# Attention phase: the ScalarE completion counter for the exponent parts, and the accumulation flags of the residual matmuls in the skip product

A Trainium2 kernel in raw Bass, reviewed for correctness before it was run.

## The reference

~~~python
import numpy as np
import jax
import jax.numpy as jnp
def _softmax(x, axis=-1):
    return jax.nn.softmax(x, axis=axis)
def _gelu(x):
    return jax.nn.gelu(x, approximate=True)
def _silu(x):
    return jax.nn.silu(x)
def _sigmoid(x):
    return jax.nn.sigmoid(x)
def _layernorm(x, axis=-1, eps=1e-05):
    m = jnp.mean(x, axis=axis, keepdims=True)
    v = jnp.var(x, axis=axis, keepdims=True)
    return (x - m) / jnp.sqrt(v + eps)
def _scatter_add(tgt, idx, src, axis=0):
    return tgt.at[idx].add(src)
def _segment_sum(src, seg, n):
    return jax.ops.segment_sum(src, seg, n)
kernel_name = 'mk_gnn_preln_d4_gnn_r32_1d6e05'
def setup_inputs(seed: int=0):
    np.random.seed(seed)
    _w = jnp.asarray
    def _rec_inputs():
        import jax
        import jax.numpy as jnp
        _gk = jax.random.key(seed)
        x = -0.000202 + 1 * jax.random.normal(jax.random.fold_in(_gk, 1), (50000, 128), jnp.float32)
        src = jax.random.randint(jax.random.fold_in(_gk, 2), (25000,), 0, 50000, jnp.int32)
        dst = jax.random.randint(jax.random.fold_in(_gk, 3), (25000,), 0, 50000, jnp.int32)
        _o = jnp.argsort(dst, stable=True)
        src = src[_o]
        dst = dst[_o]
        edge_type_16 = jax.random.randint(jax.random.fold_in(_gk, 12), (25000,), 0, 16, jnp.int32)
        return (x, src, dst, edge_type_16)
    x, src, dst, edge_type_16 = _rec_inputs()
    def _L0_gnn_setup():
        import jax, jax.numpy as jnp
        import numpy as np
        N = 50000
        E = 25000
        D = 128
        H = 4
        Dh = D // H
        def _transformer_conv(x, src, dst, qw, qb, kw, kb, vw, vb, sw, sb):
            n = x.shape[0]
            q = (x @ qw + qb).reshape(n, H, Dh)
            k = (x @ kw + kb).reshape(n, H, Dh)
            v = (x @ vw + vb).reshape(n, H, Dh)
            logits = jnp.einsum('ehd,ehd->eh', q[dst], k[src]) / jnp.sqrt(jnp.float32(Dh))
            m = jax.ops.segment_max(logits, dst, num_segments=n)
            e = jnp.exp(logits - m[dst])
            s = jax.ops.segment_sum(e, dst, num_segments=n)
            alpha = e / (s[dst] + 1e-16)
            msg = v[src] * alpha[:, :, None]
            out = jax.ops.segment_sum(msg, dst, num_segments=n)
            out = out.reshape(n, H * Dh)
            return out + x @ sw + sb
        key = jax.random.key(seed)
        ks = jax.random.split(key, 12)
        inp = {'x': jax.random.normal(ks[0], (N, D), jnp.float32), 'edge_index': jax.random.randint(ks[1], (2, E), 0, N, dtype=jnp.int64)}
        i = 2
        for l in range(2):
            for nm in ('q', 'k', 'v', 's'):
                inp[f'{nm}_w{l}'] = jax.random.normal(ks[i], (D, D), jnp.float32) / np.float32(np.sqrt(D))
                inp[f'{nm}_b{l}'] = jnp.zeros((D,), jnp.float32)
            i += 1
        return inp
    _L0_gnn_all = _L0_gnn_setup()
    _L0_gnn_in = {k: v for k, v in _L0_gnn_all.items() if k in ('q_w0', 'q_b0', 'k_w0', 'k_b0', 'v_w0', 'v_b0', 's_w0', 's_b0', 'q_w1', 'q_b1', 'k_w1', 'k_b1', 'v_w1', 'v_b1', 's_w1', 's_b1')}
    del _L0_gnn_all
    def _L1_gnn_setup():
        import jax, jax.numpy as jnp
        import numpy as np
        N = 3125
        E = 50000
        D_IN, D_HID, D_OUT = (128, 256, 128)
        def _sage_conv(x, src, dst, W_l, b_l, W_r, num_nodes):
            msg = x[src]
            agg = jax.ops.segment_sum(msg, dst, num_segments=num_nodes)
            deg = jax.ops.segment_sum(jnp.ones((src.shape[0],), x.dtype), dst, num_segments=num_nodes)
            agg = agg / jnp.maximum(deg, 1.0)[:, None]
            return agg @ W_l + b_l + x @ W_r
        key = jax.random.key(seed)
        ks = jax.random.split(key, 8)
        x = jax.random.normal(ks[0], (N, D_IN), dtype=jnp.float32)
        edge_index = jax.random.randint(ks[1], (2, E), 0, N, dtype=jnp.int64)
        s0 = 1.0 / np.sqrt(D_IN)
        s1 = 1.0 / np.sqrt(D_HID)
        Wl0 = jax.random.uniform(ks[2], (D_IN, D_HID), jnp.float32, -s0, s0)
        bl0 = jnp.zeros((D_HID,), jnp.float32)
        Wr0 = jax.random.uniform(ks[3], (D_IN, D_HID), jnp.float32, -s0, s0)
        Wl1 = jax.random.uniform(ks[4], (D_HID, D_OUT), jnp.float32, -s1, s1)
        bl1 = jnp.zeros((D_OUT,), jnp.float32)
        Wr1 = jax.random.uniform(ks[5], (D_HID, D_OUT), jnp.float32, -s1, s1)
        return {'x': x, 'edge_index': edge_index, 'Wl0': Wl0, 'bl0': bl0, 'Wr0': Wr0, 'Wl1': Wl1, 'bl1': bl1, 'Wr1': Wr1}
    _L1_gnn_all = _L1_gnn_setup()
    _L1_gnn_in = {k: v for k, v in _L1_gnn_all.items() if k in ('Wl0', 'bl0', 'Wr0', 'Wl1', 'bl1', 'Wr1')}
    del _L1_gnn_all
    def _L2_gnn_setup():
        import jax, jax.numpy as jnp
        import numpy as np
        N_NODES = 3125
        N_EDGES = 50000
        N_FEAT = 128
        HIDDEN = 128
        N_CLASSES = 128
        N_RATES = 16
        EMBED = 64
        def gcn_conv(x, edge_index, W, b):
            n = x.shape[0]
            src, dst = (edge_index[0], edge_index[1])
            h = x @ W
            deg = jax.ops.segment_sum(jnp.ones(src.shape[0], dtype=h.dtype), dst, num_segments=n) + 1.0
            dinv = jax.lax.rsqrt(deg)
            norm = dinv[src] * dinv[dst]
            agg = jax.ops.segment_sum(h[src] * norm[:, None], dst, num_segments=n)
            agg = agg + h * (dinv * dinv)[:, None]
            return agg + b
        key = jax.random.key(seed)
        ks = jax.random.split(key, 12)
        graph = jax.random.normal(ks[0], (N_NODES, N_FEAT), dtype=jnp.float32)
        edge_index = jax.random.randint(ks[1], (2, N_EDGES), 0, N_NODES, dtype=jnp.int64)
        rates = jax.random.normal(ks[2], (N_RATES,), dtype=jnp.float32)
        s = lambda fan_in: 1.0 / np.sqrt(fan_in)
        W1 = jax.random.normal(ks[3], (N_FEAT, HIDDEN), dtype=jnp.float32) * s(N_FEAT)
        b1 = jnp.zeros((HIDDEN,), dtype=jnp.float32)
        W2 = jax.random.normal(ks[4], (2 * HIDDEN, N_CLASSES), dtype=jnp.float32) * s(2 * HIDDEN)
        b2 = jnp.zeros((N_CLASSES,), dtype=jnp.float32)
        e1_w = jax.random.normal(ks[5], (N_RATES, EMBED), dtype=jnp.float32) * s(N_RATES)
        e1_b = jax.random.normal(ks[6], (EMBED,), dtype=jnp.float32) * s(N_RATES)
        e2_w = jax.random.normal(ks[7], (EMBED, HIDDEN), dtype=jnp.float32) * s(EMBED)
        e2_b = jax.random.normal(ks[8], (HIDDEN,), dtype=jnp.float32) * s(EMBED)
        return {'graph': graph, 'edge_index': edge_index, 'rates': rates, 'W1': W1, 'b1': b1, 'W2': W2, 'b2': b2, 'e1_w': e1_w, 'e1_b': e1_b, 'e2_w': e2_w, 'e2_b': e2_b}
    _L2_gnn_all = _L2_gnn_setup()
    _L2_gnn_in = {k: v for k, v in _L2_gnn_all.items() if k in ('rates', 'W1', 'b1', 'W2', 'b2', 'e1_w', 'e1_b', 'e2_w', 'e2_b')}
    del _L2_gnn_all
    def _L3_gnn_setup():
        import jax, jax.numpy as jnp
        import numpy as np
        N_NODES = 3125
        N_EDGES = 18750
        D_IN = 128
        D_OUT = 128
        N_REL = 16
        N_BASES = 8
        key = jax.random.key(seed)
        ks = jax.random.split(key, 6)
        x = jax.random.normal(ks[0], (N_NODES, D_IN), dtype=jnp.float32)
        edge_index = jax.random.randint(ks[1], (2, N_EDGES), 0, N_NODES, dtype=jnp.int64)
        edge_type = jax.random.randint(ks[2], (N_EDGES,), 0, N_REL, dtype=jnp.int64)
        b_lim = float(np.sqrt(6.0 / (D_IN + D_OUT)))
        c_lim = float(np.sqrt(6.0 / (N_REL + N_BASES)))
        w_lim = float(np.sqrt(6.0 / (D_IN + D_OUT)))
        bases = jax.random.uniform(ks[3], (N_BASES, D_IN, D_OUT), jnp.float32, -b_lim, b_lim)
        coefficients = jax.random.uniform(ks[4], (N_REL, N_BASES), jnp.float32, -c_lim, c_lim)
        w_self = jax.random.uniform(ks[5], (D_OUT, D_IN), jnp.float32, -w_lim, w_lim)
        return {'x': x, 'edge_index': edge_index, 'edge_type': edge_type, 'bases': bases, 'coefficients': coefficients, 'w_self': w_self}
    _L3_gnn_all = _L3_gnn_setup()
    _L3_gnn_in = {k: v for k, v in _L3_gnn_all.items() if k in ('bases', 'coefficients', 'w_self')}
    del _L3_gnn_all
    return {'x': x, 'src': src, 'dst': dst, 'edge_type_16': edge_type_16, 'L0_gnn_q_w0': _L0_gnn_in['q_w0'], 'L0_gnn_q_b0': _L0_gnn_in['q_b0'], 'L0_gnn_k_w0': _L0_gnn_in['k_w0'], 'L0_gnn_k_b0': _L0_gnn_in['k_b0'], 'L0_gnn_v_w0': _L0_gnn_in['v_w0'], 'L0_gnn_v_b0': _L0_gnn_in['v_b0'], 'L0_gnn_s_w0': _L0_gnn_in['s_w0'], 'L0_gnn_s_b0': _L0_gnn_in['s_b0'], 'L0_gnn_q_w1': _L0_gnn_in['q_w1'], 'L0_gnn_q_b1': _L0_gnn_in['q_b1'], 'L0_gnn_k_w1': _L0_gnn_in['k_w1'], 'L0_gnn_k_b1': _L0_gnn_in['k_b1'], 'L0_gnn_v_w1': _L0_gnn_in['v_w1'], 'L0_gnn_v_b1': _L0_gnn_in['v_b1'], 'L0_gnn_s_w1': _L0_gnn_in['s_w1'], 'L0_gnn_s_b1': _L0_gnn_in['s_b1'], 'L1_gnn_Wl0': _L1_gnn_in['Wl0'], 'L1_gnn_bl0': _L1_gnn_in['bl0'], 'L1_gnn_Wr0': _L1_gnn_in['Wr0'], 'L1_gnn_Wl1': _L1_gnn_in['Wl1'], 'L1_gnn_bl1': _L1_gnn_in['bl1'], 'L1_gnn_Wr1': _L1_gnn_in['Wr1'], 'L2_gnn_rates': _L2_gnn_in['rates'], 'L2_gnn_W1': _L2_gnn_in['W1'], 'L2_gnn_b1': _L2_gnn_in['b1'], 'L2_gnn_W2': _L2_gnn_in['W2'], 'L2_gnn_b2': _L2_gnn_in['b2'], 'L2_gnn_e1_w': _L2_gnn_in['e1_w'], 'L2_gnn_e1_b': _L2_gnn_in['e1_b'], 'L2_gnn_e2_w': _L2_gnn_in['e2_w'], 'L2_gnn_e2_b': _L2_gnn_in['e2_b'], 'L3_gnn_bases': _L3_gnn_in['bases'], 'L3_gnn_coefficients': _L3_gnn_in['coefficients'], 'L3_gnn_w_self': _L3_gnn_in['w_self']}
def reference(x, src, dst, edge_type_16, L0_gnn_q_w0, L0_gnn_q_b0, L0_gnn_k_w0, L0_gnn_k_b0, L0_gnn_v_w0, L0_gnn_v_b0, L0_gnn_s_w0, L0_gnn_s_b0, L0_gnn_q_w1, L0_gnn_q_b1, L0_gnn_k_w1, L0_gnn_k_b1, L0_gnn_v_w1, L0_gnn_v_b1, L0_gnn_s_w1, L0_gnn_s_b1, L1_gnn_Wl0, L1_gnn_bl0, L1_gnn_Wr0, L1_gnn_Wl1, L1_gnn_bl1, L1_gnn_Wr1, L2_gnn_rates, L2_gnn_W1, L2_gnn_b1, L2_gnn_W2, L2_gnn_b2, L2_gnn_e1_w, L2_gnn_e1_b, L2_gnn_e2_w, L2_gnn_e2_b, L3_gnn_bases, L3_gnn_coefficients, L3_gnn_w_self):
    import jax
    import jax.numpy as jnp
    def _L0_gnn_ref(x, edge_index, q_w0, q_b0, k_w0, k_b0, v_w0, v_b0, s_w0, s_b0, q_w1, q_b1, k_w1, k_b1, v_w1, v_b1, s_w1, s_b1):
        import jax, jax.numpy as jnp
        import numpy as np
        N = 50000
        E = 25000
        D = 128
        H = 4
        Dh = D // H
        def _transformer_conv(x, src, dst, qw, qb, kw, kb, vw, vb, sw, sb):
            n = x.shape[0]
            q = (x @ qw + qb).reshape(n, H, Dh)
            k = (x @ kw + kb).reshape(n, H, Dh)
            v = (x @ vw + vb).reshape(n, H, Dh)
            logits = jnp.einsum('ehd,ehd->eh', q[dst], k[src]) / jnp.sqrt(jnp.float32(Dh))
            m = jax.ops.segment_max(logits, dst, num_segments=n)
            e = jnp.exp(logits - m[dst])
            s = jax.ops.segment_sum(e, dst, num_segments=n)
            alpha = e / (s[dst] + 1e-16)
            msg = v[src] * alpha[:, :, None]
            out = jax.ops.segment_sum(msg, dst, num_segments=n)
            out = out.reshape(n, H * Dh)
            return out + x @ sw + sb
        src, dst = (edge_index[0], edge_index[1])
        h = _transformer_conv(x, src, dst, q_w0, q_b0, k_w0, k_b0, v_w0, v_b0, s_w0, s_b0)
        h = jax.nn.relu(h)
        h = _transformer_conv(h, src, dst, q_w1, q_b1, k_w1, k_b1, v_w1, v_b1, s_w1, s_b1)
        return h
    def _L1_gnn_ref(x, edge_index, Wl0, bl0, Wr0, Wl1, bl1, Wr1):
        import jax, jax.numpy as jnp
        import numpy as np
        N = 3125
        E = 50000
        D_IN, D_HID, D_OUT = (128, 256, 128)
        def _sage_conv(x, src, dst, W_l, b_l, W_r, num_nodes):
            msg = x[src]
            agg = jax.ops.segment_sum(msg, dst, num_segments=num_nodes)
            deg = jax.ops.segment_sum(jnp.ones((src.shape[0],), x.dtype), dst, num_segments=num_nodes)
            agg = agg / jnp.maximum(deg, 1.0)[:, None]
            return agg @ W_l + b_l + x @ W_r
        src, dst = (edge_index[0], edge_index[1])
        n = x.shape[0]
        h = _sage_conv(x, src, dst, Wl0, bl0, Wr0, n)
        h = jax.nn.relu(h)
        out = _sage_conv(h, src, dst, Wl1, bl1, Wr1, n)
        return out
    def _L2_gnn_ref(graph, edge_index, rates, W1, b1, W2, b2, e1_w, e1_b, e2_w, e2_b):
        import jax, jax.numpy as jnp
        import numpy as np
        N_NODES = 3125
        N_EDGES = 50000
        N_FEAT = 128
        HIDDEN = 128
        N_CLASSES = 128
        N_RATES = 16
        EMBED = 64
        def gcn_conv(x, edge_index, W, b):
            n = x.shape[0]
            src, dst = (edge_index[0], edge_index[1])
            h = x @ W
            deg = jax.ops.segment_sum(jnp.ones(src.shape[0], dtype=h.dtype), dst, num_segments=n) + 1.0
            dinv = jax.lax.rsqrt(deg)
            norm = dinv[src] * dinv[dst]
            agg = jax.ops.segment_sum(h[src] * norm[:, None], dst, num_segments=n)
            agg = agg + h * (dinv * dinv)[:, None]
            return agg + b
        h = jax.nn.relu(gcn_conv(graph, edge_index, W1, b1))
        r = jnp.maximum(rates @ e1_w + e1_b, 0.0) @ e2_w + e2_b
        n = h.shape[0]
        h = jnp.concatenate([h, jnp.broadcast_to(r, (n, r.shape[0]))], axis=1)
        return gcn_conv(h, edge_index, W2, b2)
    def _L3_gnn_ref(x, edge_index, edge_type, bases, coefficients, w_self):
        import jax, jax.numpy as jnp
        import numpy as np
        N_NODES = 3125
        N_EDGES = 18750
        D_IN = 128
        D_OUT = 128
        N_REL = 16
        N_BASES = 8
        out = x @ w_self.T
        weights = jnp.einsum('rb,bio->rio', coefficients, bases)
        row, col = (edge_index[0], edge_index[1])
        xc = x[col]
        n_rel = weights.shape[0]
        msg = jnp.zeros((xc.shape[0], w_self.shape[0]), dtype=x.dtype)
        for r in range(n_rel):
            sel = (edge_type == r)[:, None]
            msg = msg + jnp.where(sel, xc @ weights[r], jnp.zeros((), x.dtype))
        out = out.at[row].add(msg)
        return out
    edge_index = jnp.stack([src, dst])
    h = jnp.maximum(_layernorm(x, axis=-1), 0.0)
    x = x + _L0_gnn_ref(h, edge_index, L0_gnn_q_w0, L0_gnn_q_b0, L0_gnn_k_w0, L0_gnn_k_b0, L0_gnn_v_w0, L0_gnn_v_b0, L0_gnn_s_w0, L0_gnn_s_b0, L0_gnn_q_w1, L0_gnn_q_b1, L0_gnn_k_w1, L0_gnn_k_b1, L0_gnn_v_w1, L0_gnn_v_b1, L0_gnn_s_w1, L0_gnn_s_b1)
    h = jnp.maximum(_layernorm(x, axis=-1), 0.0)
    x = x + _L1_gnn_ref(h, edge_index, L1_gnn_Wl0, L1_gnn_bl0, L1_gnn_Wr0, L1_gnn_Wl1, L1_gnn_bl1, L1_gnn_Wr1)
    h = jnp.maximum(_layernorm(x, axis=-1), 0.0)
    x = x + _L2_gnn_ref(h, edge_index, L2_gnn_rates, L2_gnn_W1, L2_gnn_b1, L2_gnn_W2, L2_gnn_b2, L2_gnn_e1_w, L2_gnn_e1_b, L2_gnn_e2_w, L2_gnn_e2_b)
    h = jnp.maximum(_layernorm(x, axis=-1), 0.0)
    x = x + _L3_gnn_ref(h, edge_index, edge_type_16, L3_gnn_bases, L3_gnn_coefficients, L3_gnn_w_self)
    return x
_drawn_inputs = setup_inputs
def setup_inputs(seed=0):
    import zlib
    import numpy as np
    out = dict(_drawn_inputs(seed))
    spreads = {'L0_gnn_q_b0': (0.0, 2.0),
     'L0_gnn_k_b0': (0.0, 2.0),
     'L0_gnn_v_b0': (0.0, 0.1),
     'L0_gnn_s_b0': (0.0, 0.1),
     'L0_gnn_q_b1': (0.0, 2.0),
     'L0_gnn_k_b1': (0.0, 2.0),
     'L0_gnn_v_b1': (0.0, 0.1),
     'L0_gnn_s_b1': (0.0, 0.1),
     'L1_gnn_bl0': (0.0, 0.1),
     'L1_gnn_bl1': (0.0, 0.1),
     'L2_gnn_b1': (0.0, 0.1),
     'L2_gnn_b2': (0.0, 0.1)}
    factors = {'L0_gnn_q_w0': 2.765, 'L0_gnn_k_w0': 2.828, 'L0_gnn_k_w1': 2.702}
    for name, (base, spread) in spreads.items():
        noise = np.random.default_rng([zlib.crc32(name.encode()), seed]).standard_normal(out[name].shape)
        drawn = base * np.exp(spread * noise) if base else spread * noise
        out[name] = jnp.asarray(drawn.astype(out[name].dtype))
    for name, factor in factors.items():
        out[name] = (out[name] * factor).astype(out[name].dtype)
    return out
~~~

## The kernel before

This version failed with a data race:

~~~text
RaceCondition: Single-core race (core 0)
READ(attend0_over0) without proper synchronization with prior op WRITE(attend0_over0) which is Activation instruction #2404, but this READ is only synchronized with Activation instructions through #2401.
Prior Instruction I-8280 : ACT Activation wait:S[attend0_ahead_ready0]>=R[Activation_Activation_walk_fori_8229_i_snap_8232] out=[dt.float32@attend0_over0_set:[[512, 128], [1, 512]]] in=[dt.float32@attend0_ahead0_set:[[512, 128], [1, 512]], 0, 1, 0] func=ActivationFunctionType.Relu  update:S[attend0_parts_ready0]++1
Current Instruction I-8283 : ACT Activation wait:S[attend0_parts_ready0]>=R[Activation_Activation_walk_fori_8229_i_snap_8232] out=[dt.float32@attend0_keep0_set:[[512, 128], [1, 512]]] in=[dt.float32@attend0_over0_set:[[512, 128], [1, 512]], 0, -1, 0] func=ActivationFunctionType.Exp 
~~~

Parts that the change does not touch are left out, as marked.

~~~python
from contextlib import ExitStack
import concourse.bass as bass
from concourse import mybir
F32 = mybir.dt.float32
I32 = mybir.dt.int32
BF16 = mybir.dt.bfloat16
ALU = mybir.AluOpType
ACT = mybir.ActivationFunctionType
N = 50000
E = 25000
D = 128
P = 128
T = 4
GROUP = T * P
CHAINS = 4
NG = -(-E // GROUP)
SLOTS = NG * GROUP
ROWS = SLOTS + N
NT = 2 * T
NODES = NT * P
NODE_TURNS = -(-N // (CHAINS * NODES))
NODE_TAIL = (N - (NODE_TURNS - 1) * CHAINS * NODES) // NT
HEADS = 4
REL = 16
BASES = 8
FAR = 1e30
NO_ROW = 100000.0
OUT_ROWS = N + GROUP + 1
EPS = 1e-5
SOFT_EPS = 1e-16
# ... lines 31 to 46 left out
class Phase:
    def __init__(self, nc, name, chains=CHAINS, late_first=False):
        self.nc, self.name, self.stack, self.sems, self.counts = nc, name, ExitStack(), [], []
        self.chains, self.turns, self.rest = range(chains), NG // chains, range(NG % chains)
        self.order = list(reversed(self.chains) if late_first else self.chains)
        self.waits_stood = self.sem("waits_stood")
    def sb(self, name, shape, dtype=F32):
        return self.stack.enter_context(self.nc.sbuf_tensor(f"{self.name}_{name}", shape, dtype))
    def psum(self, name, shape):
        return self.stack.enter_context(self.nc.psum_tensor(f"{self.name}_{name}", shape, F32))
# ... lines 57 to 72 left out
    def sem(self, name):
        s = self.nc.alloc_semaphore(f"{self.name}_{name}")
        self.sems.append(s)
        return s
    def each(self, name, per=1, unit=1, primed=False, soft=False):
        all_chains = [Count(self.sem(f"{name}{u}"), per, unit, primed) for u in self.chains]
        if primed:
# ... lines 80 to 127 left out
    def stand(self, eng):
        eng.sem_inc(self.waits_stood, 1)
    def prime(self, eng, cell, anything, soft=False):
        for n, (c, by_gpsimd) in enumerate(self.counts):
            if by_gpsimd != soft:
# ... lines 133 to 215 left out
def edge_structure(nc, w, s):
# ... lines 217 to 238 left out
    with nc.Block() as block:
# ... lines 240 to 271 left out
        def _(pe):
            pe.wait_ge(ones_in, 48)
            def step(k, i, u):
                if k == 3:
                    pe.wait_ge(*equal_made[u].done(i))
                    pe.wait_ge(*repeats[u].before(i))
                    for t in range(T):
                        for a in range(t):
                            pe.matmul(bank[u][:, t, 0:1], equal[u][:, a, t * P:(t + 1) * P],
                                      one_col[:, 0:1], start=(a == 0), stop=False)
                        ins = pe.matmul(bank[u][:, t, 0:1], equal_before[u][:, t, :], one_col[:, 0:1],
                                        start=(t == 0), stop=True)
# ... lines 284 to 317 left out
        def _(pl):
# ... lines 319 to 325 left out
            for g in range(NG):
                for t in range(T):
                    pl.indirect_dma_start(
                        s["row_of_node"], bass.IndirectOffsetOnAxis(ap=put[:, g, t:t + 1], axis=0),
                        slot_id[:, g, t:t + 1], None, bounds_check=N - 1, oob_is_err=False
                    ).then_inc(slots_in, 16)
            pl.wait_ge(slots_in, 16 * NG * T)
# ... lines 333 to 466 left out
def dense_chain(nc, x, out, w, s):
# ... lines 468 to 503 left out
    WHAT = [(ident[:, :], w["ident"]), (ws0[:, :], w["s_w0"]), (ws1[:, :], w["s_w1"]), (w1[:, :], w["W1"]),
# ... lines 505 to 517 left out
    STEPS, LAG = 20, [5 * u for u in ph.chains]
    FULL, LAST = {u: P for u in ph.chains}, {0: NODE_TAIL}
# ... lines 520 to 694 left out
                elif k == 10:
                    norm.scalar_root(act, u, i, 2, eps, wd)
                    act.wait_ge(*lr_mm[u].at(i, 2))
                    act.wait_ge(*stored[1][u].done(i))
                    copy_tab(u, wd).then_inc(t3_ready[u].sem, 1)
                elif k == 11:
                    act.wait_ge(*stored[2][u].done(i))
                    norm.scalar_apply(act, u, i, 2, h[u], xr[u], wd)
                elif k == 12:
                    features(u, 3, i, wd)
                elif k == 13:
                    act.wait_ge(*w1_mm[u].at(i))
                    relu(g_f[u], u, b_1[:, :], wd).then_inc(g5_ready[u].sem, 1)
                elif k == 14:
                    norm.scalar_root(act, u, i, 3, eps, wd)
                elif k == 15:
                    act.wait_ge(*stored[4][u].done(i))
                    norm.scalar_apply(act, u, i, 3, h[u], xr[u], wd)
                elif k == 16:
                    features(u, 4, i, wd)
            walk(act, step)
        @block.vector
        def _(dve):
            dve.memset(eps[:, :], EPS).then_inc(eps_set, 1)
            dve.wait_ge(weights_in, loaded)
            rate_mm["vector"](dve, rate_row, rates_set)
            dve.wait_ge(rates_set, 1)
            dve.tensor_tensor(rate_b2[:, :], rate_row[:, :], b_2[:, :], ALU.add).then_inc(rates_set, 1)
            def add(to, u, of, wd):
                return dve.tensor_tensor(to[u][:wd, :, :], bank[u][:wd, :, :], of, ALU.add)
            def step(k, i, u, wd, _):
                if k == 1:
                    dve.wait_ge(*x_loaded[u].at(i))
                    norm.vector_stats(dve, u, i, 0, x_in[u], wd)
                elif k in (2, 6, 11, 15):
                    norm.vector_scale(dve, u, i, (2, 6, 11, 15).index(k), wd)
                elif k in (5, 10, 14):
                    n = (5, 10, 14).index(k) + 1
                    dve.wait_ge(*(x1_mm[u].at(i) if n == 1 else lr_mm[u].at(i, 1) if n == 2 else w2_mm[u].at(i)))
                    dve.wait_ge(*kept[u].at(i, n))
                    add(xr, u, xr[u][:wd, :, :], wd).then_inc(x_ready[u].sem, 1)
                    if n == 3:
                        dve.wait_ge(*stored[3][u].done(i))
                        add(tab, u, rate_row[:wd, :].rearrange("p (o d) -> p o d", o=1).to_broadcast((wd, NT, D)),
                            wd).then_inc(t5_ready[u].sem, 1)
                    dve.wait_ge(*x_ready[u].at(i, n))
                    norm.vector_stats(dve, u, i, n, xr[u], wd)
                elif k == 17:
                    dve.wait_ge(*self_mm[u].at(i))
                    dve.wait_ge(*stored[7][u].before(i))
                    add(last, u, xr[u][:wd, :, :], wd).then_inc(out_ready[u].sem, 1)
            walk(dve, step)
        @block.gpsimd
        def _(pl):
            pl.wait_ge(weights_in, loaded)
            pl.wait_ge(rates_set, 2)
            def keep(u, of, row, wd):
                return pl.tensor_tensor(xr[u][:wd, :, :], of[u][:wd, :, :], row[:wd, :].rearrange(
                    "p (o d) -> p o d", o=1).to_broadcast((wd, NT, D)), ALU.add)
            def gather(t, u):
                pl.indirect_dma_start(found[u][:, t:t + 1], None, s["row_of_node"], bass.IndirectOffsetOnAxis(
                    ap=idx[u][:, 0, t:t + 1], axis=0)).then_inc(gathered[u].sem, 16)
                pl.indirect_dma_start(ends[u][:, t, :], None, x, bass.IndirectOffsetOnAxis(
                    ap=idx[u][:, 1, t:t + 1], axis=0)).then_inc(gathered[u].sem, 16)
            def step(k, i, u, wd, _):
                if k == 1:
                    pl.wait_ge(*x_loaded[u].at(i))
                    pl.wait_ge(*out_ready[u].before(i))
                    keep(u, x_in, b_s1, wd).then_inc(kept[u].sem, 1)
                elif k == 6:
                    pl.wait_ge(*norm.out[u].at(i, 2))
                    keep(u, xr, b_l1, wd).then_inc(kept[u].sem, 1)
                elif k == 11:
                    pl.wait_ge(*norm.out[u].at(i, 3))
                    keep(u, xr, rate_b2, wd).then_inc(kept[u].sem, 1)
                elif k in (2, 4, 7, 9):
                    if k == 2:
                        pl.wait_ge(*idx_in[u].at(i))
                        pl.wait_ge(*ends_out[u].before(i))
                        ph.stand(pl)
                    gather((2, 4, 7, 9).index(k), u)
            walk(pl, step)
    ph.end()
def rate_row_steps(nc, ph, w, bank, weights_in, steps):
    rates = ph.sb("rates", [REL, 1])
    e1w, e1b = ph.sb("e1w", [REL, 64]), ph.sb("e1b", [64, 1])
    e2w, e2b = ph.sb("e2w", [64, D]), ph.sb("e2b", [P, 1])
    w2b = ph.sb("w2b", [P, D])
    hidden, r_col, r_mat = ph.sb("rate_hidden", [64, 1]), ph.sb("r_col", [P, 1]), ph.sb("r_mat", [P, P])
    what = [(rates[:, :], column(w["rates"])), (e1w[:, :], w["e1_w"]), (e1b[:, :], column(w["e1_b"])),
            (e2w[:, :], w["e2_w"]), (e2b[:, :], column(w["e2_b"])), (w2b[:, :], w["W2"][D:2 * D, :])]
    rates_in = ph.sem("rates_in")
    def load(sp):
        load_weights(sp, rates_in, what)
        sp.wait_ge(rates_in, 16 * len(what))
        ph.stand(sp)
        sp.dma_start(ph_cell[:, :], w["ident"][0:1, 0:1]).then_inc(weights_in, 16)
    ph_cell = ph.sb("rates_cell", [1, 1])
    def tensor(pe):
        pe.matmul(bank[0:64, 0, 0:1], e1w[:, :], rates[:, :], start=True, stop=True).then_inc(steps, 1)
        pe.wait_ge(steps, 3)
        pe.matmul(bank[:, 1, 0:1], e2w[:, :], hidden[:, :], start=True, stop=True).then_inc(steps, 1)
        pe.wait_ge(steps, 6)
        pe.matmul(bank[:, 3, :], r_mat[:, :], w2b[:, :], start=True, stop=True)
        pe.matmul(bank[:, 2, 0:1], w2b[:, :], r_col[:, :], start=True, stop=True).then_inc(steps, 1)
    def vector(dve, row, done, col=None):
        dve.wait_ge(steps, 1)
        dve.tensor_scalar(hidden[:, :], bank[0:64, 0, 0:1], e1b[:, :], None, ALU.add).then_inc(steps, 1)
        dve.wait_ge(steps, 2)
        dve.tensor_scalar(hidden[:, :], hidden[:, :], 0.0, None, ALU.max).then_inc(steps, 1)
        dve.wait_ge(steps, 4)
        dve.tensor_scalar(r_col[:, :], bank[:, 1, 0:1], e2b[:, :], None, ALU.add).then_inc(steps, 1)
        dve.wait_ge(steps, 5)
        dve.tensor_copy(r_mat[:, :], r_col[:, :].to_broadcast((P, P))).then_inc(steps, 1)
        dve.wait_ge(steps, 7)
        if row is not None:
            dve.tensor_copy(row[:, :], bank[:, 3, :]).then_inc(done, 1)
        else:
            dve.tensor_copy(col[:, :], bank[:, 2, 0:1]).then_inc(done, 1)
    return {"load": load, "tensor": tensor, "vector": vector}
def attend(nc, w, s, level):
    first = level == 0
    ph = Phase(nc, f"attend{level}")
    cell = ph.sb("cell", [1, P])
    ident, spread = ph.sb("ident", [P, P]), ph.sb("spread", [P, P])
    wq, wk, wv, ws = (ph.sb(f"w{c}", [P, D]) for c in "qkvs")
    b_q, b_k, b_v, b_s = (ph.sb(f"b_{c}", [P, 1]) for c in "qkvs")
    eps = ph.sb("eps", [P, 1])
    src_idx, dst_idx = ph.sb("src_idx", [P, NG, T], I32), ph.sb("dst_idx", [P, NG, T], I32)
    src, dst = ph.sbs("src", [P, T, D]), ph.sbs("dst", [P, T, D])
    src_f, dst_f, q_f, qk_f = (ph.sbs(n, [P, T, P]) for n in ("src_f", "dst_f", "q_f", "qk_f"))
    mask = ph.sbs("mask", [P, GROUP], BF16)
    logit = ph.sbs("logit", [P, GROUP + 1])
    above, ahead = ph.sbs("above", [P, GROUP]), ph.sbs("ahead", [P, GROUP])
    over, under = ph.sbs("over", [P, GROUP]), ph.sbs("under", [P, GROUP])
    keep, power = ph.sbs("keep", [P, GROUP]), ph.sbs("power", [P, GROUP])
    message = ph.sbs("message", [P, T, P])
    total, summed = ph.sbs("total", [P, T, P]), ph.sbs("summed", [P, T, P])
    guarded, inverse = ph.sbs("guarded", [P, T, HEADS]), ph.sbs("inverse", [P, T, HEADS])
    inverse_row, mean, mixed = (ph.sbs(n, [P, T, P]) for n in ("inverse_row", "mean", "mixed"))
    row = ph.sbs("row", [P, T, D])
    x_row = h_f = norm = None
    if not first:
        x_row, h_f, norm = ph.sbs("x_row", [P, T, D]), ph.sbs("h_f", [P, T, P]), Norm(ph)
    bank = ph.banks()
    weights_in, eps_set, zeros_set, idx_in = (ph.sem(n) for n in ("weights_in", "eps_set", "zeros_set", "idx_in"))
    src_in, dst_in = ph.each("src_in", per=T, unit=16), ph.each("dst_in", per=T, unit=16)
    mask_in, x_in = ph.each("mask_in", unit=16), ph.each("x_in", unit=16)
    turned = ph.each("turned", per=2, primed=True)
    src_ready, dst_ready = ph.each("src_ready"), ph.each("dst_ready")
    q_mm, k_mm, v_mm, logit_mm = (ph.each(n) for n in ("q_mm", "k_mm", "v_mm", "logit_mm"))
    q_ready, qk_ready = ph.each("q_ready"), ph.each("qk_ready")
    skip_mm = ph.each("skip_mm", primed=True)
    logit_ready = ph.each("logit_ready", primed=True)
    above_ready = ph.each("above_ready", primed=True)
    ahead_ready, parts_ready, power_ready = (ph.each(n) for n in ("ahead_ready", "parts_ready", "power_ready"))
    message_ready = ph.each("message_ready")
    total_ready, sum_ready = ph.each("total_ready", primed=True), ph.each("sum_ready", primed=True)
    total_turned, inverse_turned = ph.each("total_turned"), ph.each("inverse_turned")
    guard_ready, inverse_ready, spread_ready = (ph.each(n) for n in ("guard_ready", "inverse_ready", "spread_ready"))
    mean_ready, mixed_ready = ph.each("mean_ready"), ph.each("mixed_ready")
    out_turned, row_turned = ph.each("out_turned"), ph.each("row_turned")
    done = ph.each("done", primed=True)
    stored = ph.each("stored", per=1 if first else 3, unit=16, primed=True)
    WHAT = [(ident[:, :], w["ident"]), (wq[:, :], w[f"q_w{level}"]), (wk[:, :], w[f"k_w{level}"]),
            (wv[:, :], w[f"v_w{level}"]), (ws[:, :], w[f"s_w{level}"]), (spread[:, :], w["head_spread"]),
            (b_q[:, :], column(w[f"q_b{level}"])), (b_k[:, :], column(w[f"k_b{level}"])),
            (b_v[:, :], column(w[f"v_b{level}"])), (b_s[:, :], column(w[f"s_b{level}"]))]
    loaded = 16 * len(WHAT)
    STEPS = 18 if first else 22
    with nc.Block() as block:
        @block.sync
        def _(sp):
            ph.prime(sp, cell, w["ident"])
            if first:
                for to, k in ((src_idx, 0), (dst_idx, 1)):
                    sp.dma_start(to[:, :, :], s["edge_ends"][:, :, k * T:(k + 1) * T].rearrange("g p j -> p g j")
                                 ).then_inc(idx_in, 16)
            else:
                sp.dma_start(src_idx[:, :, :], s["src_rows"].rearrange("g p j -> p g j")).then_inc(idx_in, 16)
                sp.dma_start(dst_idx[:, :, :].rearrange("p g j -> p (g j)"), s["dst_rows"]).then_inc(idx_in, 16)
            load_weights(sp, weights_in, WHAT)
            def step(k, i, u):
                g = ph.down(i, u)
                if k == 1:
                    sp.wait_ge(*above_ready[u].before(i))
                    ph.stand(sp)
                    sp.dma_start(mask[u][:, :], over_partitions(s["far_mask"][bass.ds(g * GROUP, GROUP)])
                                 ).then_inc(mask_in[u].sem, 16)
                    if not first:
                        sp.wait_ge(*skip_mm[u].before(i))
                        ph.stand(sp)
                        sp.dma_start(flat(x_row[u][:, :, :]), group_of(s["x_rows"], g)).then_inc(x_in[u].sem, 16)
                elif k == 17 and first:
                    sp.wait_ge(*done[u].at(i))
                    ph.stand(sp)
                    sp.dma_start(table_rows(s["table"][1], g), flat(row[u][:, :, :])).then_inc(stored[u].sem, 16)
                elif k == 16 and not first:
                    sp.wait_ge(*mixed_ready[u].at(i))
                    ph.stand(sp)
                    sp.dma_start(group_of(s["x1_f"], g), flat(mixed[u][:, :, :])).then_inc(stored[u].sem, 16)
                elif k == 20 and not first:
                    sp.wait_ge(*norm.out[u].at(i))
                    ph.stand(sp)
                    sp.dma_start(table_rows(s["table"][2], g), flat(row[u][:, :, :])).then_inc(stored[u].sem, 16)
                elif k == 22:
                    sp.wait_ge(*done[u].at(i))
                    ph.stand(sp)
                    sp.dma_start(group_of(s["h_f"], g), flat(h_f[u][:, :, :])).then_inc(stored[u].sem, 16)
            ph.walk(sp, STEPS, step)
            for u in ph.chains:
                sp.wait_ge(*stored[u].done(ph.last_turn(u)))
        @block.gpsimd
        def _(pl):
            pl.wait_ge(idx_in, 32)
            for i, u in ph.groups():
                pl.wait_ge(*turned[u].before(i))
                for rows, idx, rows_in in ((src, src_idx, src_in), (dst, dst_idx, dst_in)):
                    for t in range(T):
                        pl.indirect_dma_start(
                            rows[u][:, t, :], None, s["table"][level],
                            bass.IndirectOffsetOnAxis(ap=idx[:, ph.down(i, u), t:t + 1], axis=0)
                        ).then_inc(rows_in[u].sem, 16)
        @block.tensor
        def _(pe):
            pe.wait_ge(weights_in, loaded)
            def step(k, i, u):
                a, b = bank[u]
                if k == 1:
                    pe.wait_ge(*done[u].before(i))
                    pe.wait_ge(*src_in[u].done(i))
                    turn_to_features(pe, a, src[u], ident).then_inc(turned[u].sem, 1)
                    pe.wait_ge(*dst_in[u].done(i))
                    turn_to_features(pe, b, dst[u], ident).then_inc(turned[u].sem, 1)
                elif k == 3:
                    pe.wait_ge(*src_ready[u].at(i))
                    pe.wait_ge(*dst_ready[u].at(i))
                    product_features(pe, a, wq[:, :], dst_f[u]).then_inc(q_mm[u].sem, 1)
                    product_features(pe, b, wk[:, :], src_f[u]).then_inc(k_mm[u].sem, 1)
                elif k == 5:
                    pe.wait_ge(*q_ready[u].at(i))
                    product_features(pe, a, wv[:, :], src_f[u]).then_inc(v_mm[u].sem, 1)
                elif k == 6:
                    pe.wait_ge(*qk_ready[u].at(i))
                    product_features(pe, b, spread[:, :], qk_f[u]).then_inc(logit_mm[u].sem, 1)
                elif k == 8:
                    pe.wait_ge(*logit_ready[u].at(i))
                    skip = product_features(pe, b, ws[:, :], dst_f[u], stop=first)
                    if not first:
                        pe.wait_ge(*x_in[u].at(i))
                        for t in range(T):
                            skip = pe.matmul(b[:, t, :], x_row[u][:, t, :], ident[:, :], start=False, stop=True)
                    skip.then_inc(skip_mm[u].sem, 1)
                elif k == 12:
                    pe.wait_ge(*message_ready[u].at(i))
                    pe.wait_ge(*total_ready[u].at(i))
                    turn_to_tokens(pe, a, total[u], ident).then_inc(total_turned[u].sem, 1)
                elif k == 14:
                    pe.wait_ge(*spread_ready[u].at(i))
                    turn_to_features(pe, a, inverse_row[u], ident).then_inc(inverse_turned[u].sem, 1)
                elif k == 16:
                    pe.wait_ge(*mixed_ready[u].at(i))
                    turn_to_tokens(pe, a, mixed[u], ident).then_inc(out_turned[u].sem, 1)
                elif k == 20:
                    pe.wait_ge(*norm.out[u].at(i))
                    turn_to_features(pe, b, row[u], ident).then_inc(row_turned[u].sem, 1)
            ph.walk(pe, STEPS, step)
        @block.scalar
        def _(act):
            act.wait_ge(weights_in, loaded)
            act.wait_ge(eps_set, 1)
            act.wait_ge(zeros_set, 4)
            def step(k, i, u):
                a, b = bank[u]
                if k == 2:
                    act.wait_ge(*turned[u].at(i, 1))
                    act.activation(flat(src_f[u][:, :, :]), flat(a[:, :, :]), ACT.Copy).then_inc(src_ready[u].sem, 1)
                    act.wait_ge(*turned[u].at(i, 2))
                    act.activation(flat(dst_f[u][:, :, :]), flat(b[:, :, :]), ACT.Copy).then_inc(dst_ready[u].sem, 1)
                elif k == 4:
                    act.wait_ge(*q_mm[u].at(i))
                    act.activation(flat(q_f[u][:, :, :]), flat(a[:, :, :]), ACT.Identity, bias=b_q[:, :]
                                   ).then_inc(q_ready[u].sem, 1)
                elif k == 7:
                    n = (u + 1) % CHAINS
                    act.wait_ge(*logit_mm[u].at(i))
                    act.wait_ge(*(above_ready[n].before(i) if n else above_ready[n].done(i)))
                    act.activation(logit[n][:, GROUP:GROUP + 1], b[:, 0, 0:1], ACT.Copy)
                    act.activation(logit[u][:, 0:GROUP], flat(b[:, :, :]), ACT.Copy).then_inc(logit_ready[u].sem, 1)
                elif k == 9:
                    act.wait_ge(*ahead_ready[u].at(i))
                    act.activation(over[u][:, :], ahead[u][:, :], ACT.Relu).then_inc(parts_ready[u].sem, 1)
                    act.activation(under[u][:, :], ahead[u][:, :], ACT.Relu, scale=-1.0).then_inc(parts_ready[u].sem, 1)
                    act.wait_ge(*parts_ready[u].at(i, 1))
                    act.activation(keep[u][:, :], over[u][:, :], ACT.Exp, scale=-1.0)
                    act.wait_ge(*parts_ready[u].at(i, 2))
                    act.activation(power[u][:, :], under[u][:, :], ACT.Exp, scale=-1.0
                                   ).then_inc(power_ready[u].sem, 1)
                elif k == 14:
                    act.wait_ge(*inverse_ready[u].at(i))
                    act.activation(inverse_row[u][:, :, :].rearrange("p j (h d) -> p (j h) d", h=HEADS),
                                   inverse[u][:, :, :].rearrange("p j (h o) -> p (j h) o", o=1)
                                   .to_broadcast((P, T * HEADS, D // HEADS)), ACT.Copy
                                   ).then_inc(spread_ready[u].sem, 1)
                elif k == 17 and first:
                    act.wait_ge(*out_turned[u].at(i))
                    act.wait_ge(*stored[u].before(i))
                    act.activation(flat(row[u][:, :, :]), flat(a[:, :, :]), ACT.Relu).then_inc(done[u].sem, 1)
                elif k == 18 and not first:
                    norm.scalar_root(act, u, i, 0, eps)
                elif k == 19:
                    act.wait_ge(*stored[u].before(i))
                    norm.scalar_apply(act, u, i, 0, row[u], a)
                elif k == 21:
                    act.wait_ge(*row_turned[u].at(i))
                    act.activation(flat(h_f[u][:, :, :]), flat(b[:, :, :]), ACT.Copy).then_inc(done[u].sem, 1)
            ph.walk(act, STEPS, step)
        @block.vector
        def _(dve):
            dve.memset(eps[:, :], EPS).then_inc(eps_set, 1)
            for z in (logit[0][:, GROUP:GROUP + 1], above[-1][:, 0:1], total[-1][:, 0, 0:1], summed[-1][:, 0, 0:1]):
                dve.memset(z, 0.0).then_inc(zeros_set, 1)
            dve.wait_ge(weights_in, loaded)
            dve.wait_ge(zeros_set, 4)
            def step(k, i, u):
                a, b = bank[u]
                if k == 5:
                    dve.wait_ge(*q_ready[u].at(i))
                    dve.wait_ge(*k_mm[u].at(i))
                    dve.scalar_tensor_tensor(out=flat(qk_f[u][:, :, :]), in0=flat(b[:, :, :]), scalar=b_k[:, :],
                                             in1=flat(q_f[u][:, :, :]), op0=ALU.add, op1=ALU.mult
                                             ).then_inc(qk_ready[u].sem, 1)
                elif k == 8:
                    dve.wait_ge(*logit_ready[u].at(i))
                    dve.wait_ge(*last_of(logit_ready, u, i))
                    dve.wait_ge(*mask_in[u].at(i))
                    dve.wait_ge(*last_of(above_ready, u, i))
                    dve.tensor_tensor_scan(out=above[u][:, ::-1], data0=logit[u][:, GROUP:0:-1], data1=mask[u][:, :],
                                           initial=above[u - 1][:, 0:1], op0=ALU.max, op1=ALU.add
                                           ).then_inc(above_ready[u].sem, 1)
                    dve.wait_ge(*above_ready[u].at(i))
                    dve.tensor_tensor(ahead[u][:, :], logit[u][:, 0:GROUP], above[u][:, :], ALU.subtract
                                      ).then_inc(ahead_ready[u].sem, 1)
                elif k == 11:
                    dve.wait_ge(*power_ready[u].at(i))
                    dve.wait_ge(*v_mm[u].at(i))
                    dve.scalar_tensor_tensor(out=flat(message[u][:, :, :]), in0=flat(a[:, :, :]), scalar=b_v[:, :],
                                             in1=power[u][:, :], op0=ALU.add, op1=ALU.mult
                                             ).then_inc(message_ready[u].sem, 1)
                    dve.wait_ge(*last_of(total_ready, u, i))
                    dve.tensor_tensor_scan(out=flat(total[u][:, :, :])[:, ::-1], data0=keep[u][:, ::-1],
                                           data1=power[u][:, ::-1], initial=total[u - 1][:, 0, 0:1],
                                           op0=ALU.mult, op1=ALU.add).then_inc(total_ready[u].sem, 1)
                elif k == 12:
                    dve.wait_ge(*message_ready[u].at(i))
                    dve.wait_ge(*last_of(sum_ready, u, i))
                    dve.tensor_tensor_scan(out=flat(summed[u][:, :, :])[:, ::-1], data0=keep[u][:, ::-1],
                                           data1=flat(message[u][:, :, :])[:, ::-1],
                                           initial=summed[u - 1][:, 0, 0:1], op0=ALU.mult, op1=ALU.add
                                           ).then_inc(sum_ready[u].sem, 1)
                elif k == 13:
                    dve.wait_ge(*total_turned[u].at(i))
                    dve.tensor_scalar(guarded[u][:, :, :], a[:, :, 0:D:D // HEADS], SOFT_EPS, None, ALU.add
                                      ).then_inc(guard_ready[u].sem, 1)
                    dve.wait_ge(*guard_ready[u].at(i))
                    dve.reciprocal(inverse[u][:, :, :], guarded[u][:, :, :]).then_inc(inverse_ready[u].sem, 1)
                elif k == 15:
                    dve.wait_ge(*inverse_turned[u].at(i))
                    dve.wait_ge(*sum_ready[u].at(i))
                    dve.tensor_tensor(flat(mean[u][:, :, :]), flat(a[:, :, :]), flat(summed[u][:, :, :]), ALU.mult
                                      ).then_inc(mean_ready[u].sem, 1)
                    dve.wait_ge(*mean_ready[u].at(i))
                    dve.wait_ge(*skip_mm[u].at(i))
                    if not first:
                        dve.wait_ge(*stored[u].before(i))
                    dve.scalar_tensor_tensor(out=flat(mixed[u][:, :, :]), in0=flat(b[:, :, :]), scalar=b_s[:, :],
                                             in1=flat(mean[u][:, :, :]), op0=ALU.add, op1=ALU.add
                                             ).then_inc(mixed_ready[u].sem, 1)
                elif k == 17 and not first:
                    dve.wait_ge(*out_turned[u].at(i))
                    norm.vector_stats(dve, u, i, 0, a)
                elif k == 18 and not first:
                    norm.vector_scale(dve, u, i, 0)
            ph.walk(dve, STEPS, step)
    ph.end()
class RunSums:
    def __init__(self, ph, s, level, mask, col, own=False):
        self.ph, self.s, self.table, self.mask, self.col = ph, s, s["table"][level], mask, col
        self.idx = ph.sb("idx", [P, NG, T], I32)
        self.rows = ph.sbs("rows", [P, T, D])
        self.own = ph.sbs("own", [P, T, D]) if own else None
        self.sums = ph.sbs("sums", [P, GROUP])
        self.idx_in = ph.sem("idx_in")
        self.own_in = ph.each("own_in", unit=16)
        self.rows_in = ph.each("rows_in", per=T, unit=16)
        self.both_ready = ph.each("both_ready", primed=True)
        self.scaled_ready = ph.each("scaled_ready")
        self.turned = ph.each("sums_turned", primed=True)
        self.summed = ph.each("summed", primed=True)
        self.zeros_set = ph.sem("sums_zero")
    def load_indices(self, sp):
        sp.dma_start(self.idx[:, :, :], self.s["src_rows"].rearrange("g p j -> p g j")
                     ).then_inc(self.idx_in, 16)
    def load_own(self, sp, u, i):
        sp.wait_ge(*self.both_ready[u].before(i))
        self.ph.stand(sp)
        sp.dma_start(flat(self.own[u][:, :, :]), table_rows(self.table, self.ph.down(i, u))
# ... lines 1102 to 1169 left out
def sage_hidden(nc, w, s, mask):
# ... lines 1171 to 1190 left out
    WHAT = [(ident[:, :], w["ident"]), (rate[:, :], s["cols"][0]),
# ... lines 1192 to 1197 left out
    with nc.Block() as block:
# ... lines 1199 to 1220 left out
        def _(pe):
            pe.wait_ge(weights_in, loaded)
            def step(k, i, u):
# ... lines 1224 to 1226 left out
                elif k == 2:
# ... lines 1228 to 1230 left out
                    for c in range(2):
                        product_features(pe, bank[u][1 - c], wr0[:, c, :], h_f[u], stop=False)
                        pe.matmul(flat(bank[u][1 - c][:, :, :]), wl0[:, c, :], ga.sums[u][:, :], start=False,
                                  stop=True).then_inc(g3_mm[u].sem, 1)
                elif k == 3:
# ... lines 1236 to 1240 left out
                    ins.then_inc(t3_mm[u].sem, 1)
                    product_features(pe, bank[u][0], wr1[:, 0, :], g3_f[u][0], stop=False)
                    product_features(pe, bank[u][0], wr1[:, 1, :], g3_f[u][1], start=False
                                     ).then_inc(skip_mm[u].sem, 1)
            ph.walk(pe, 8, step)
# ... lines 1246 to 1287 left out
def sage_out(nc, w, s, mask):
# ... lines 1289 to 1304 left out
    WHAT = [(ident[:, :], w["ident"]), (centre[:, :], w["centre"]), (mean_col[:, :], w["mean_col"]),
# ... lines 1306 to 1386 left out
def gcn_hidden(nc, w, s, mask):
# ... lines 1388 to 1401 left out
    WHAT = [(ident[:, :], w["ident"]), (w1[:, :], w["W1"]), (w2[:, :], w["W2"][0:D, :]),
# ... lines 1403 to 1477 left out
def gcn_out(nc, out, w, s, mask):
# ... lines 1479 to 1497 left out
    WHAT = [(ident[:, :], w["ident"]), (centre[:, :], w["centre"]), (mean_col[:, :], w["mean_col"]),
            (b_2[:, :], column(w["b2"])), (w_self[:, :], w["w_self"]), (root[:, :], s["cols"][1])]
    loaded = 16 * len(WHAT)
    with nc.Block() as block:
# ... lines 1502 to 1514 left out
        def _(pl):
# ... lines 1516 to 1518 left out
            def scatter(i, u):
                pl.wait_ge(*out_ready[u].at(i))
                for t in range(T):
                    pl.indirect_dma_start(
                        out, bass.IndirectOffsetOnAxis(ap=put[:, ph.down(i, u), t:t + 1], axis=0),
                        out_row[u][:, t, :], None, bounds_check=N - 1, oob_is_err=False
                    ).then_inc(scattered[u].sem, 16)
            ahead = 6
# ... lines 1527 to 1604 left out
def relations(nc, out, w, s):
# ... lines 1606 to 1634 left out
    WHAT = [(ident[:, :], w["ident"]), (bases[:, :, :], w["bases"].rearrange("b i o -> i b o")),
            (table[:, :], w["coefficients"])]
    loaded = 16 * len(WHAT)
    STEPS = 4 + T
# ... lines 1639 to 1774 left out
def gnn(nc, x, out, w, s):
# ... lines 1776 to 1780 left out
    with nc.sbuf_tensor("run_mask", [P, SLOTS], BF16) as mask:
# ... lines 1782 to 1814 left out
def kernel(**inputs):
    import numpy as np
    import concourse.bacc as bacc
    from concourse.bass_utils import run_bass_kernel_spmd
    nc = bacc.Bacc("TRN2", target_bir_lowering=False, num_devices=1)
    arrays = lay_out(np, inputs)
    w = {k: nc.dram_tensor(f"in_{k}", a.shape, mybir.dt.from_np(a.dtype), kind="ExternalInput").ap()
         for k, a in arrays.items()}
    out = nc.dram_tensor("out_x", (OUT_ROWS, D), F32, kind="ExternalOutput").ap()
    def scratch(name, shape, dtype=F32):
        return nc.dram_tensor(name, shape, dtype, kind="Internal").ap()
# ... lines 1826 to 1840 left out
~~~

## The change

The attention phase computes a running, numerically safe softmax along sorted edges. ScalarE splits `ahead` into its positive and negative parts (`over`, `under`) and exponentiates each into `keep` and `power`. The change declares `parts_ready` with two increments per turn, so that the waits `at(i, 1)` and `at(i, 2)` name this turn's two Relu writes. It also marks the four residual matmuls at level 1 as one accumulation group with the skip product, closed by the last of the four.

~~~diff
--- before.py
+++ after.py
@@ -846,9 +846,9 @@
     q_ready, qk_ready = ph.each("q_ready"), ph.each("qk_ready")
     skip_mm = ph.each("skip_mm", primed=True)
     logit_ready = ph.each("logit_ready", primed=True)
     above_ready = ph.each("above_ready", primed=True)
-    ahead_ready, parts_ready, power_ready = (ph.each(n) for n in ("ahead_ready", "parts_ready", "power_ready"))
+    ahead_ready, parts_ready, power_ready = ph.each("ahead_ready"), ph.each("parts_ready", per=2), ph.each("power_ready")
     message_ready = ph.each("message_ready")
     total_ready, sum_ready = ph.each("total_ready", primed=True), ph.each("sum_ready", primed=True)
     total_turned, inverse_turned = ph.each("total_turned"), ph.each("inverse_turned")
     guard_ready, inverse_ready, spread_ready = (ph.each(n) for n in ("guard_ready", "inverse_ready", "spread_ready"))
@@ -942,9 +942,9 @@
                     skip = product_features(pe, b, ws[:, :], dst_f[u], stop=first)
                     if not first:
                         pe.wait_ge(*x_in[u].at(i))
                         for t in range(T):
-                            skip = pe.matmul(b[:, t, :], x_row[u][:, t, :], ident[:, :], start=False, stop=True)
+                            skip = pe.matmul(b[:, t, :], x_row[u][:, t, :], ident[:, :], start=False, stop=(t == T - 1))
                     skip.then_inc(skip_mm[u].sem, 1)
                 elif k == 12:
                     pe.wait_ge(*message_ready[u].at(i))
                     pe.wait_ge(*total_ready[u].at(i))
~~~

## The check

The check is the build for the chip, then a run in the instruction-level simulator with its race detector on. The run must end, and the outputs must be finite and agree with the reference within bounds. The ways it can end:

A. it passes
B. a data race: two accesses to the same memory (SBUF, PSUM or DRAM) that nothing orders, a PSUM bank conflict among them
C. a semaphore race: a wait that different increments can meet, or an increment or clear that is not ordered with a wait and can change what the wait sees
D. deadlock or hang: instructions wait on each other for ever, whether the build finds the cycle, the simulator stops, or the run times out
E. NaN or inf turns up in an output or on the way
F. wrong values: finite, but they differ from the reference by more than the check allows
G. a read of memory that was never written or still holds another tile's data, or an access out of bounds
H. the build refuses the kernel: no space, an operand or instruction that the hardware rules do not allow, or a check of the builder such as low-precision accumulation
I. the chip stops the program with an error

## The review, before the run

**`parts_ready` (reason for the earlier failure).** Two ScalarE instructions increment it per turn: the writes of `over` and `under`. With `per=1` the first wait was for i, counting turns from 1. Turn 1 was right by luck. In turn 2 the semaphore already held 2, so the Exp read `over` unguarded.

With `per=2` the waits become 2(i−1)+1 and 2(i−1)+2. In turn 2 the semaphore starts at 2 and the waits are 3 and 4, met only by that turn's own writes. `NG` is 49, so there are 12 full turns and one rest turn on chain 0. The final counts are 26 on chain 0 and 24 on the others. `turned` already uses `per=2` with `at(i, 1)` and `at(i, 2)`. Only ScalarE increments and waits on `parts_ready`, in order, so no other increment can meet the wait. `Count` itself is not shown.

**Reuse of `over`, `under`, `keep`, `power`.**
- ScalarE writes them after `ahead_ready[u].at(i)`. VectorE raises that after `logit_ready[u].at(i)`, which ScalarE raised after the previous turn's Exps. The same-engine reuse is therefore ordered through VectorE.
- VectorE's previous reads of `keep` (the `total` and `summed` scans) and of `power` precede its step 8 of the next turn, provided `walk` finishes one turn before the next.
- The `keep` Exp has no increment. `power_ready` comes from a later ScalarE instruction, so it covers `keep`.

**`logit` boundary column.** It is written before chain `n`'s scan and signalled by `logit_ready[u]`, which the scan awaits through `last_of`. The wrap case waits on `above_ready[0].done(i)`, which of this turn's `logit_ready` counts needs only `logit_ready[0]`, so there is no cycle.

**`total`, `summed`, `message`.** `total` is rewritten only after VectorE has passed `total_turned`. The carried columns follow `last_of`. `message` is rewritten after a fresh `power_ready`. Safe.

**PSUM bank `a`.** V product, then `message_ready`, `total` transpose, guard, `spread_ready`, inverse transpose, mean, `mixed_ready`, output transpose, `done`. Each overwrite waits on the last reader.

**PSUM bank `b`.** K product, `qk_ready`, logits, `logit_ready`, skip, `mixed_ready`, and at level 1 the row transpose. Ordered.

**Accumulation flags.** The skip product is called with `stop=False` at level 1 and must start the whole 512-column bank. The four residual matmuls use `start=False`, so each adds to written columns. The Trainium skill's PSUM page says `last_mm` has no observable hardware effect, so values do not change. A bookkeeping check per bank is satisfied by a close on `t == T - 1`. A check per column would see three slices left open. The bank view fits the 2 KiB zero region better. This is a small residual doubt.

**Level 1 stores.** `stored` has `per=3`. VectorE waits for the three previous stores before rewriting `mixed`. ScalarE waits before `row`, and that wait precedes the `h_f` write. `x_row` waits on `skip_mm[u].before(i)`. Safe.

**Space and operands.** The semaphore count and SBUF are unchanged by the diff, and the earlier version built. The tuple assignment still yields three lists.

**Numerics.** `above` may be −1e30, so `ahead` is +1e30, `keep` is exp(−1e30)=0 and `power` is exp(0)=1. No inf arises. The recurrence total·exp(−over)+exp(−under) is the running-max softmax. Padding depends on `far_mask`, which is not shown.

**What the earlier run shows.** It got through the earlier phases and into turn 2 of `attend0`. Everything after that point is unproven by it: level 1, and whichever later phases `gnn` runs. They follow the same per-chain count discipline, but large parts are not visible. The place of least trust is the unseen remainder: `Norm` reading PSUM at level 1, then the sage, gcn and relation phases.

A 0.60, B 0.14, C 0.04, D 0.04, E 0.02, F 0.09, G 0.04, H 0.02, I 0.01

Forecast: A.

## The result

The version passed the check. It also gave the right result on a Trainium2 chip.

## Why

**The Relu to Exp hand-off on ScalarE.** The earlier run decides this place. Its message shows the Exp waiting on `attend0_parts_ready0` for the same register that the Relu uses to wait on `attend0_ahead_ready0`. `ahead_ready` gets one increment per turn, so that register is the turn number.

Two Relus increment `parts_ready` per turn. Under one increment per turn, the wait in turn 1 asked for 1, which only the first Relu could give. In turn 2 it asked for 2, and turn 1 had already left the semaphore at 2. The Exp could then start before the new `over` was written.

With `ph.each("parts_ready", per=2)` the turn 2 waits become 3 and 4. Only turn 2's own Relus reach those values. Chain 0 runs 13 turns and ends at 26; the other chains run 12 and end at 24. A third increment per turn, or a return to the default `per`, would let an old count meet the wait again. Program order on ScalarE does not replace the wait, as the report itself shows with both instructions on that engine.

**`keep` without its own increment.** The Exp into `keep` signals nothing. The Exp into `power` comes later on ScalarE and raises `power_ready`, and VectorE awaits that before scanning `keep`. The detector's wording "synchronized with Activation instructions through #2401" shows that it credits an engine's progress as a prefix, so the later increment covers the earlier Exp. Moving the increment to the `keep` Exp would have left `power` unguarded.

**Reuse in the next turn.** The next `over` write waits on `ahead_ready[u].at(i)`. VectorE raises that after its earlier scans of `keep` and `power` on the same chain. It also comes after a `logit_ready` that ScalarE raised after the previous turn's Exps.

**Numbers.** The scan computes `max` first and then adds the mask. Each result is therefore at least the logit read at that scan step plus the mask value, so repeated masks cannot pile up to infinity. With the mask at about -1e30, `ahead` is about 1e30, `keep` is 0 and `power` is 1, and the running sum restarts at 1. Swapping the signs of the two Relus would turn decaying factors into wrong weights.

**The skip product at level 1.** The product into `b` is issued with `stop=False`. The four residual matmuls then add into `b[:, t, :]` with `start=False`, and the last one closes the group. `skip_mm` is raised on that last matmul, and VectorE awaits it before reading `b`. VectorE's read of `b` also comes after its wait on `inverse_turned`, which TensorE raises in step 14, after the residual matmuls of step 8, so `skip_mm` is not the sole cover of that read. The Trainium skill's page "PSUM — Partial Sum Buffer" says that setting `last_mm` has no observable effect on hardware, so on the chip the changed flag should not alter the sums.

**What is not settled.** The earlier run stopped in `attend0`, and the residual matmuls run only at level 1. No run shows whether the old `stop=True` on every slice would have been accepted; that version of level 1 was not run to that point. The two edits were tested together, so the pass does not show that the second was needed. The bodies of `Count`, `walk` and `product_features` are left out; the pass supports what is inferred about them here without proving each step.

## On a chip

The Trainium skill's page "ScalarE: Activation LUTs" gives a measured error of up to 165 ULP for the chip's table-based `Exp` over inputs in [1,2). Here the run on a Trainium2 chip also gave the right result, for these inputs only.

## The review in hindsight

The forecast was right. The deciding step was "In turn 2 the semaphore starts at 2 and the waits are 3 and 4, met only by that turn's own writes." The paragraph around it works out the counter over two turns and checks that no other engine increments it.

Two steps were thinner than they looked. "No inf arises" was concluded from one mask addition. The value carried by the scan was not followed through repeated masks, although `op0=ALU.max, op1=ALU.add` bounds it at once. The cover of `keep` by a later increment was asserted from instruction order alone, while the printed race message, with its "through #2401", gives direct support.

The doubt over a per-column check of the `stop` flags was fairly kept small. The pass removes it for the new form and says nothing of the old one.

## What to carry to other kernels

When two instructions increment one semaphore in each loop turn, declare and count both, and work the wait values out for turn 2 as well as turn 1. A wait that is right in the first turn can be met by leftovers in the second. A write and a read on the same engine need such a wait or an explicit drain too. When a version fails early in the program, treat every later phase of it as not run.
